# A change to a kernel

A Trainium2 kernel in Tile for eight cores. Each change is traced through the code before it is run; then its result is given, and at the end why.

## The reference

~~~python
import numpy as np
import jax
import jax.numpy as jnp
def _softmax(x, axis=-1):
    return jax.nn.softmax(x, axis=axis)
def _gelu(x):
    return jax.nn.gelu(x, approximate=True)
def _silu(x):
    return jax.nn.silu(x)
def _sigmoid(x):
    return jax.nn.sigmoid(x)
def _layernorm(x, axis=-1, eps=1e-05):
    m = jnp.mean(x, axis=axis, keepdims=True)
    v = jnp.var(x, axis=axis, keepdims=True)
    return (x - m) / jnp.sqrt(v + eps)
def _scatter_add(tgt, idx, src, axis=0):
    return tgt.at[idx].add(src)
def _segment_sum(src, seg, n):
    return jax.ops.segment_sum(src, seg, n)
kernel_name = 'mk_adaln_ffn_d1_seqx_r4_23ee62'
def setup_float32(seed: int=0):
    np.random.seed(seed)
    _w = jnp.asarray
    def _rec_inputs():
        import jax
        import jax.numpy as jnp
        _rk = jax.random.key(0)
        x = -0.0003929 + 0.9999 * jax.random.normal(jax.random.fold_in(_rk, 1), (2, 1024, 256), jnp.float32)
        _lenS = 1024 - jax.random.randint(jax.random.fold_in(_rk, 7), (2,), 0, max(1, 1024 // 4) + 1, jnp.int32)
        _lenS2 = 1024 - jax.random.randint(jax.random.fold_in(_rk, 8), (2,), 0, max(1, 1024 // 4) + 1, jnp.int32)
        cond_256 = -0.0209273 + 1.04763 * jax.random.normal(jax.random.fold_in(_rk, 11), (2, 64), jnp.float32)
        return (x, cond_256)
    x, cond_256 = _rec_inputs()
    def _L0_cond_setup():
        import jax, jax.numpy as jnp
        import numpy as np
        EPS = 1e-08
        def hamilton(q1, q2):
            w1, x1, y1, z1 = (q1[..., i, :] for i in range(4))
            w2, x2, y2, z2 = (q2[..., i, :] for i in range(4))
            w = w1 * w2 - x1 * x2 - y1 * y2 - z1 * z2
            x = w1 * x2 + x1 * w2 + y1 * z2 - z1 * y2
            y = w1 * y2 - x1 * z2 + y1 * w2 + z1 * x2
            z = w1 * z2 + x1 * y2 - y1 * x2 + z1 * w2
            return jnp.stack([w, x, y, z], axis=-2)
        def _normalize(q):
            return q / jnp.sqrt(jnp.sum(q * q, axis=0, keepdims=True) + EPS)
        key = jax.random.key(0)
        k1, k2, k3, k4 = jax.random.split(key, 4)
        B, T, d_model = (4, 1024, 256)
        quat_dim = d_model // 4
        x = jax.random.normal(k1, (B, T, d_model), dtype=jnp.float32)
        q_left = jax.random.normal(k2, (4, quat_dim), dtype=jnp.float32)
        q_right = jax.random.normal(k3, (4, quat_dim), dtype=jnp.float32)
        spectral_gate = jax.random.uniform(k4, (1, 1, 1, quat_dim), dtype=jnp.float32)
        return {'x': x, 'q_left': q_left, 'q_right': q_right, 'spectral_gate': spectral_gate}
    _L0_cond_all = _L0_cond_setup()
    _L0_cond_in = {k: v for k, v in _L0_cond_all.items() if k in ('q_right', 'spectral_gate')}
    del _L0_cond_all
    def _L0_ffn_setup():
        import jax, jax.numpy as jnp
        import numpy as np
        E = 8
        key = jax.random.key(0)
        k0, k1, k2, k3 = jax.random.split(key, 4)
        B, S, H, F = (4, 1024, 256, 1024)
        x = jax.random.normal(k0, (B, S, H), jnp.float32)
        Wr = jax.random.normal(k1, (E, H), jnp.float32) * 0.02
        W1 = jax.random.normal(k2, (E, H, F), jnp.float32) * 0.02
        b1 = jnp.zeros((E, F), jnp.float32)
        W2 = jax.random.normal(k3, (E, F, H), jnp.float32) * 0.02
        b2 = jnp.zeros((E, H), jnp.float32)
        return {'x': x, 'Wr': Wr, 'W1': W1, 'b1': b1, 'W2': W2, 'b2': b2}
    _L0_ffn_all = _L0_ffn_setup()
    _L0_ffn_in = {k: v for k, v in _L0_ffn_all.items() if k in ('Wr', 'W1', 'b1', 'W2', 'b2')}
    del _L0_ffn_all
    return {'x': x, 'cond_256': cond_256, 'L0_cond_q_right': _L0_cond_in['q_right'], 'L0_cond_spectral_gate': _L0_cond_in['spectral_gate'], 'L0_ffn_Wr': _L0_ffn_in['Wr'], 'L0_ffn_W1': _L0_ffn_in['W1'], 'L0_ffn_b1': _L0_ffn_in['b1'], 'L0_ffn_W2': _L0_ffn_in['W2'], 'L0_ffn_b2': _L0_ffn_in['b2']}
def reference_float32(x, cond_256, L0_cond_q_right, L0_cond_spectral_gate, L0_ffn_Wr, L0_ffn_W1, L0_ffn_b1, L0_ffn_W2, L0_ffn_b2):
    import jax
    import jax.numpy as jnp
    def _L0_cond_ref(x, q_left, q_right, spectral_gate):
        import jax, jax.numpy as jnp
        import numpy as np
        EPS = 1e-08
        def hamilton(q1, q2):
            w1, x1, y1, z1 = (q1[..., i, :] for i in range(4))
            w2, x2, y2, z2 = (q2[..., i, :] for i in range(4))
            w = w1 * w2 - x1 * x2 - y1 * y2 - z1 * z2
            x = w1 * x2 + x1 * w2 + y1 * z2 - z1 * y2
            y = w1 * y2 - x1 * z2 + y1 * w2 + z1 * x2
            z = w1 * z2 + x1 * y2 - y1 * x2 + z1 * w2
            return jnp.stack([w, x, y, z], axis=-2)
        def _normalize(q):
            return q / jnp.sqrt(jnp.sum(q * q, axis=0, keepdims=True) + EPS)
        B, T, d_model = x.shape
        quat_dim = d_model // 4
        x_quat = x.reshape(B, T, 4, quat_dim)
        x_spectral = jnp.fft.fft(x_quat, axis=1)
        x_filtered = jnp.fft.ifft(x_spectral * spectral_gate, axis=1).real.astype(x.dtype)
        q_left_n = _normalize(q_left)
        q_right_n = _normalize(q_right)
        conj_sign = jnp.array([1.0, -1.0, -1.0, -1.0], dtype=x.dtype)[:, None]
        q_right_conj = q_right_n * conj_sign
        x_right = hamilton(x_filtered, q_right_conj)
        x_rotated = hamilton(q_left_n, x_right)
        return x_rotated.reshape(B, T, d_model)
    def _L0_ffn_ref(x, Wr, W1, b1, W2, b2):
        import jax, jax.numpy as jnp
        import numpy as np
        E = 8
        B, S, H = x.shape
        xf = x.reshape(-1, H)
        probs = jax.nn.softmax(xf @ Wr.T, axis=-1)
        eid = E - 1
        h = jax.nn.gelu(xf @ W1[eid] + b1[eid], approximate=False)
        y = (h @ W2[eid] + b2[eid]) * probs[:, eid:eid + 1]
        return y.reshape(B, S, H)
    x = x + _L0_ffn_ref(_L0_cond_ref(x, cond_256, L0_cond_q_right, L0_cond_spectral_gate), L0_ffn_Wr, L0_ffn_W1, L0_ffn_b1, L0_ffn_W2, L0_ffn_b2)
    return x
_drawn_inputs = setup_float32
def setup_float32(seed=0):
    import zlib
    import numpy as np
    out = dict(_drawn_inputs(seed))
    spreads = {'L0_ffn_b1': (0.0, 0.8), 'L0_ffn_b2': (0.0, 0.613)}
    factors = {'cond_256': 4.916,
     'L0_cond_q_right': 4.464,
     'L0_cond_spectral_gate': 7.619,
     'L0_ffn_Wr': 8.0,
     'L0_ffn_W1': 4.579,
     'L0_ffn_W2': 4.243}
    for name, (base, spread) in spreads.items():
        noise = np.random.default_rng([zlib.crc32(name.encode()), seed]).standard_normal(out[name].shape)
        drawn = base * np.exp(spread * noise) if base else spread * noise
        out[name] = jnp.asarray(drawn.astype(out[name].dtype))
    for name, factor in factors.items():
        out[name] = (out[name] * factor).astype(out[name].dtype)
    return out
def setup_inputs():
    return {k: jnp.asarray(v).astype(jnp.bfloat16) for k, v in setup_float32(0).items()}
def reference(**inputs):
    out = reference_float32(**{k: v.astype(jnp.float32) for k, v in inputs.items()})
    return jax.tree.map(lambda v: v.astype(jnp.bfloat16), out)
~~~

## The kernel

This version passes the check below.

~~~python
import numpy as np
import concourse.bass as bass
import concourse.tile as tile
from concourse import mybir
from concourse.libnrt import (
    PhysicalAddress,
    get_dma_mask_from_physical,
    logical_to_physical_core_id,
)
BF = mybir.dt.bfloat16
F32 = mybir.dt.float32
ALU = mybir.AluOpType
ACTF = mybir.ActivationFunctionType
AX = mybir.AxisListType
ET = mybir.EngineType
GROUPS = [list(range(8))]
EPS = 1e-8
E7 = 7
def input_shard_spec():
    return {"x": ("core_a", ("core_b", "hbm"), None)}
def _sign_table():
    s = np.array([[0, -1, -1, -1], [1, 0, -1, 1], [1, 1, 0, -1], [1, -1, 1, 0]], float)
    r = np.zeros((4, 4, 4))
    which = [[0, 1, 2, 3], [1, 0, 3, 2], [2, 3, 0, 1], [3, 2, 1, 0]]
    sign = [[1, -1, -1, -1], [1, 1, 1, -1], [1, -1, 1, 1], [1, 1, -1, 1]]
    conj = [1, -1, -1, -1]
    for i in range(4):
        for j in range(4):
            n = which[i][j]
            r[i, j, n] = sign[i][j] * conj[n]
    both = np.stack([r, np.einsum("im,mjn->ijn", s, r)])
    tab = np.zeros((2, 2, 2, 4, 4))
    for jj in range(2):
        for k in range(2):
            tab[jj, :, k] = both[:, :, 2 * k + jj, :]
    return tab
def _constants():
    import ml_dtypes
    tab = _sign_table().reshape(2, 2, 2, 2, 2, 4)
    return tab.transpose(5, 0, 1, 3, 4, 2).reshape(4, 32).astype(ml_dtypes.bfloat16)
def kernel(tc, ins, outs):
    nc = tc.nc
    x, cond, qr, gate = ins["x"], ins["cond_256"], ins["L0_cond_q_right"], ins["L0_cond_spectral_gate"]
    wr, w1, b1, w2, b2 = (ins["L0_ffn_" + n] for n in ("Wr", "W1", "b1", "W2", "b2"))
    consts = nc.inline_tensor(_constants(), name="consts")
    out_v = outs[0][:, :, :].flatten().rearrange("(r p i f) -> p r i f", r=8, p=128, i=2)
    engines = {ET.PE, ET.Activation, ET.DVE, ET.Pool, ET.SP}
    flat = "p a b -> p (a b)"
    with (
        tc.sbuf_pool(name="sb", bufs=1) as sb,
        tc.psum_pool(name="ps", bufs=1) as ps,
        tc.manual_schedule(engines=engines),
    ):
        banks = [ps.tile([128, 512], F32, name=f"bank{n}") for n in range(8)]
        y = [banks[i][:, 0:256] for i in range(2)]
        hbank = [[banks[2 + p][:, 256 * i : 256 * i + 256] for p in range(4)] for i in range(2)]
        mps, gps, rcol, acol = banks[5][:, 256:264], banks[5][:, 264:265], banks[7][:, 0:5], banks[6][:, 0:3]
        rot_ps = [[banks[o][:, 256:384], banks[6 + o][:, 128:256]] for o in range(2)]
        lps = [banks[n][:, 384:392] for n in (1, 7)]
        tps, b1p = banks[7][:, 256:272], banks[6][:, 272:280]
        wz = sb.tile([128, 256], BF, name="wz")
        nc.vector.memset(wz[:], 0.0)
        ident = sb.tile([128, 128], BF, name="ident")
        nc.vector.memset(ident[:], 1.0)
        nc.scalar.preload_act_table(ACTF.Gelu)
        xt = sb.tile([128, 2, 256], BF, name="xt")
        nc.sync.dma_start(xt[:], x[:, :, :].flatten().rearrange("(p i d) -> p i d", p=128, i=2))
        r4 = sb.tile([4, 64], BF, name="r4")
        nc.scalar.dma_start(r4[:], qr[:, :])
        a4 = sb.tile([4, 2, 64], BF, name="a4")
        nc.sync.dma_start(a4[:].rearrange(flat), cond[:, :].flatten()[None, :].broadcast_to([4, 128]))
        tab = sb.tile([4, 2, 2, 8], BF, name="tab")
        nc.gpsimd.dma_start(tab[:].rearrange("p a b c -> p (a b c)"), consts[:, :])
        g1 = sb.tile([1, 64], BF, name="g1")
        nc.gpsimd.dma_start(g1[:], gate[0, 0, :, :])
        b1r = sb.tile([128, 128], BF, name="b1r")
        nc.vector.memset(b1r[:], 0.0)
        nc.scalar.dma_start(b1r[0:8, :], b1[E7, :].rearrange("(k p) -> k p", k=8))
        wrr = sb.tile([128, 256], BF, name="wrr")
        nc.vector.memset(wrr[:], 0.0)
        nc.gpsimd.dma_start(wrr[0:8, :], wr[:, :])
        nc.gpsimd.affine_select(ident[:], ident[:], [[-1, 128]], ALU.is_equal, 0.0, base=0, channel_multiplier=1)
        b2b = sb.tile([128, 256], BF, name="b2b")
        nc.vector.memset(rcol[:, 4:5], EPS**0.5)
        nc.vector.memset(acol[:, 2:3], EPS**0.5)
        w1t = sb.tile([128, 2, 1024], BF, name="w1t")
        w1v = w1[E7, :, :].rearrange("(k p) f -> p k f", k=2)
        nc.sync.dma_start(w1t[:, :, 0:512], w1v[:, :, 0:512])
        nc.sync.dma_start(w1t[:, :, 512:1024], w1v[:, :, 512:1024])
        w2t = sb.tile([128, 8, 256], BF, name="w2t")
        w2v = w2[E7, :, :].rearrange("(k p) d -> p k d", k=8)
        nc.sync.dma_start(w2t[:, 0:4], w2v[:, 0:4])
        nc.sync.dma_start(w2t[:, 4:8], w2v[:, 4:8])
        nc.gpsimd.dma_start(b2b[:], b2[E7 : E7 + 1, :].broadcast_to([128, 256]))
        mhalf = sb.tile([128, 1], F32, name="mhalf")
        nc.gpsimd.memset(mhalf[:], -0.5)
        mask = sb.tile([128, 64, 2], BF, name="mask")
        nc.vector.tensor_tensor(
            mask[:],
            ident[:, 0:64, None].broadcast_to([128, 64, 2]),
            ident[:, 64:128, None].broadcast_to([128, 64, 2]),
            ALU.add,
        )
        def matmul(out, lhsT, rhs, start=False, stop=True):
            nc.tensor.matmul(out, lhsT, rhs, start=start, stop=stop, skip_group_check=True)
        def transpose_x(i, k):
            matmul(y[k][:, 128 * i : 128 * i + 128], xt[:, i, 128 * k : 128 * k + 128], ident[:], start=(i == 0))
        for bank in banks[2:6]:
            matmul(bank[:], wz[:, 0:128], wz[:, None, :].broadcast_to([128, 2, 256]), start=True)
        matmul(banks[5][:, 0:256], wz[:, 0:128], wz[:])
        def pieces(col, p):
            return col[:, 2 * p : 2 * p + 2, None].broadcast_to([128, 2, 128])
        def bias(i, p):
            matmul(hbank[i][p].rearrange("p (f t) -> p f t", f=2), b1r[:], pieces(ident, p), stop=False)
        xT = sb.tile([128, 2, 256], BF, name="xT")
        for k in range(2):
            for i in range(2):
                transpose_x(i, k)
            if k == 0:
                nc.scalar.copy(xT[:, 0], y[0])
        halves = [slice(64 * jj, 64 * jj + 64) for jj in range(2)]
        for half in halves:
            matmul(rcol[half, 0:4], r4[:], ident[0:4, 0:4], start=True)
        for h in range(2):
            for half in halves:
                nc.tensor.matmul(acol[half, h : h + 1], a4[:, h], ident[0:4, 0:1], start=True, stop=True)
        prod = sb.tile([4, 2, 64], BF, name="prod")
        nc.vector.tensor_tensor(prod[:], a4[:], r4[:, None, :].broadcast_to([4, 2, 64]), ALU.mult)
        for h in range(2):
            for jj, half in enumerate(halves):
                matmul(mps[half], prod[:, h], tab[:, jj, h], stop=(h == 1))
        for half in halves:
            matmul(gps[half], g1[:], ident[0:1, 0:1])
        m = sb.tile([128, 8], BF, name="m")
        sq = sb.tile([128, 8], F32, name="sq")
        nrm = sb.tile([128, 2], F32, name="nrm")
        s = sb.tile([128, 1], F32, name="s")
        nc.scalar.activation(sq[:, 0:5], rcol, ACTF.Square, accum_out=nrm[:, 0:1])
        nc.scalar.activation(sq[:, 5:8], acol, ACTF.Square, accum_out=nrm[:, 1:2])
        nc.gpsimd.tensor_tensor(s[:], nrm[:, 0:1], nrm[:, 1:2], ALU.mult)
        nc.gpsimd.tensor_tensor(s[:], s[:], mhalf[:], ALU.pow)
        nc.scalar.copy(xT[:, 1], y[1])
        nc.vector.tensor_scalar(m[:], mps, gps, None, ALU.mult)
        rot = sb.tile([128, 2, 2, 64, 2], BF, name="rot")
        for o in range(2):
            nc.vector.tensor_tensor(
                rot[:, o],
                mask[:, None, :, :].broadcast_to([128, 2, 64, 2]),
                m[:, 4 * o : 4 * o + 4].rearrange("p (i k) -> p i k", i=2)[:, :, None, :].broadcast_to([128, 2, 64, 2]),
                ALU.mult,
            )
        b1c = sb.tile([128, 8], F32, name="b1c")
        wrT = sb.tile([128, 2, 8], BF, name="wrT")
        matmul(b1p, b1r[:], ident[:, 0:8], start=True)
        nc.scalar.copy(b1c[:], b1p)
        bias(0, 0)
        bias(0, 1)
        bias(0, 2)
        def place(copy, i, p):
            copy(hbank[i][p].rearrange("p (f t) -> p f t", f=2), pieces(b1c, p))
        place(nc.scalar.copy, 0, 3)
        place(nc.vector.tensor_copy, 1, 1)
        place(nc.vector.tensor_copy, 1, 2)
        xr = sb.tile([128, 2, 256], BF, name="xr")
        def rotate(o, i):
            cols = slice(128 * i, 128 * i + 128)
            for k in range(2):
                matmul(
                    rot_ps[o][i],
                    rot[:, o, :, :, k].rearrange("p i c -> p (i c)"),
                    xT[:, k, cols],
                    start=(i == 1 and k == 0),
                    stop=(k == 1),
                )
        rotate(0, 0)
        nc.scalar.mul(xr[:, 0, 0:128], rot_ps[0][0], s[:])
        rotate(1, 0)
        nc.vector.tensor_scalar(xr[:, 1, 0:128], rot_ps[1][0], s[:], None, ALU.mult)
        rotate(0, 1)
        nc.scalar.mul(xr[:, 0, 128:256], rot_ps[0][1], s[:])
        rotate(1, 1)
        for k in range(2):
            matmul(tps[:, 8 * k : 8 * k + 8], wrr[:, 128 * k : 128 * k + 128], ident[:, 0:8])
        nc.scalar.mul(wrT[:], tps.rearrange("p (k e) -> p k e", k=2), 0.5)
        nc.vector.tensor_scalar(xr[:, 1, 128:256], rot_ps[1][1], s[:], None, ALU.mult)
        nc.vector.tensor_copy(y[0], b2b[:])
        place(nc.scalar.copy, 1, 0)
        hT = sb.tile([128, 2, 8, 128], BF, name="hT")
        def first(i, p, ks=range(2)):
            for k in ks:
                for f in range(2):
                    matmul(
                        hbank[i][p][:, 128 * f : 128 * f + 128],
                        w1t[:, k, 256 * p + 128 * f : 256 * p + 128 * f + 128],
                        xr[:, k, 128 * i : 128 * i + 128],
                        stop=(k == 1 and f == 1),
                    )
        def act(i, p):
            nc.scalar.activation(hT[:, i, 2 * p : 2 * p + 2, :].rearrange(flat), hbank[i][p], ACTF.Gelu)
        def second(i, p):
            for f in range(2 * p, 2 * p + 2):
                matmul(y[i], hT[:, i, f, :], w2t[:, f, :], stop=(f == 7))
        def logits(i):
            for k in range(2):
                matmul(lps[i], xr[:, k, 128 * i : 128 * i + 128], wrT[:, k, :], start=(i == 1 and k == 0), stop=(k == 1))
        mx = sb.tile([128, 2], F32, name="mx")
        u = sb.tile([128, 2, 8], F32, name="u")
        v = sb.tile([128, 2, 8], F32, name="v")
        e = sb.tile([128, 2, 8], F32, name="e")
        se = sb.tile([128, 2], F32, name="se")
        p7 = sb.tile([128, 2], F32, name="p7")
        yo = [sb.tile([128, 256], BF, name=f"yo{i}") for i in range(2)]
        def largest(i):
            nc.vector.tensor_reduce(mx[:, i : i + 1], lps[i], AX.X, ALU.max)
        def tanh(i):
            nc.scalar.activation(u[:, i], lps[i], ACTF.Tanh, scale=-1.0, bias=mx[:, i : i + 1])
        def invert(i):
            nc.vector.tensor_scalar(v[:, i], u[:, i], 1.0, None, ALU.add)
            nc.vector.reciprocal(v[:, i], v[:, i])
        def prob(i):
            one = slice(i, i + 1)
            nc.vector.tensor_scalar(e[:, i], v[:, i], 1.0, -4.0, ALU.mult, ALU.add, accum_out=se[:, one])
            nc.vector.reciprocal(se[:, one], se[:, one])
            nc.vector.scalar_tensor_tensor(p7[:, one], v[:, i, E7 : E7 + 1], -0.5, se[:, one], ALU.add, ALU.mult)
        def finish(i):
            nc.vector.scalar_tensor_tensor(yo[i][:], y[i], p7[:, i : i + 1], xt[:, i, :], ALU.mult, ALU.add)
        first(0, 0, [0])
        first(0, 1, [0])
        first(0, 0, [1])
        logits(0)
        first(0, 1, [1])
        largest(0)
        place(nc.vector.tensor_copy, 1, 3)
        act(0, 0)
        tanh(0)
        invert(0)
        act(0, 1)
        first(0, 2)
        act(0, 2)
        first(0, 3)
        act(0, 3)
        nc.scalar.copy(y[1], b2b[:])
        second(0, 0)
        logits(1)
        largest(1)
        prob(0)
        first(1, 0)
        tanh(1)
        act(1, 0)
        second(0, 1)
        second(0, 2)
        second(0, 3)
        finish(0)
        invert(1)
        prob(1)
        for p in range(1, 4):
            first(1, p)
            act(1, p)
        for p in range(4):
            second(1, p)
        finish(1)
        groups = [[(0,), (1, 2, 3), (4, 5, 6, 7)], [(0,), (1, 2, 3), (4, 5), (6, 7)]]
        remote = [(i, ranks) for i in range(2) for ranks in groups[i][1:]]
        got = [sb.tile([128, len(ranks), 256], BF, name=f"got{n}") for n, (_, ranks) in enumerate(remote)]
        with tc.collective(replica_groups=GROUPS, shared_outs=[t[:] for t in got], sems=len(got)) as cc:
            masks = _masks()
            for arm in tc.SwitchCoreId([ET.Pool], n=256):
                rank = arm.logical % 8
                if rank == 0:
                    cc.wait_entry_barrier(synchronizes=[])
                    for sem, t, (_, ranks) in zip(cc.sems, got, remote):
                        cc.wait_inc(sem, sum(bin(masks[r]).count("1") for r in ranks), acquire=[t[:]])
                else:
                    dst = PhysicalAddress.from_phys(
                        logical_to_physical_core_id(arm.logical - rank, arm.node_id_4, trn_type="TRN2"),
                        node_id=arm.node_id_4,
                    )
                    for sem, t, (i, ranks) in zip(cc.sems, got, remote):
                        if rank in ranks:
                            cc.remote_dma(
                                t[:, ranks.index(rank), :],
                                yo[i][:],
                                remote_sem=sem,
                                pid=dst.pnc,
                                routing_id=dst.rid,
                                dma_engine_mask=masks[rank],
                            )
        for arm in tc.SwitchCoreId([ET.SP], n=256):
            if arm.logical % 8 == 0:
                for i in range(2):
                    nc.sync.dma_start(out_v[:, 0, i, :], yo[i][:])
                    for t, (j, ranks) in zip(got, remote):
                        if i == j:
                            nc.sync.dma_start(out_v[:, ranks[0] : ranks[-1] + 1, i, :], t[:])
def _masks():
    masks = []
    for r in range(8):
        m = 0xFFFF
        for node in range(4):
            for lg in range(0, 128, 8):
                ps = logical_to_physical_core_id(lg + r, node, trn_type="TRN2")
                pd = logical_to_physical_core_id(lg, node, trn_type="TRN2")
                m &= get_dma_mask_from_physical(ps, pd)
        masks.append(m)
    return masks
~~~

## The check

Each version is built for the chip and then run in the instruction-level simulator with its race detector on. The run must end, and the outputs must be finite and agree with the reference within bounds. A version can fail by a data race, a semaphore race, a deadlock, NaN or inf, wrong values, a read of memory that it has not written, or a refusal by the build. The simulator fills memory that was never written with NaN and refuses most reads of bytes that still belong to an earlier tile. Tile gives a tile its slot at its first write; tiles of one tag take their slots in the order in which the code first writes them, while other ready work may be reordered; a deadlock over slots is found when the kernel is built.

## Change 1, to the kernel above

~~~diff
--- before.py
+++ after.py
@@ -159,8 +159,6 @@
         def place(copy, i, p):
             copy(hbank[i][p].rearrange("p (f t) -> p f t", f=2), pieces(b1c, p))
         place(nc.scalar.copy, 0, 3)
-        place(nc.vector.tensor_copy, 1, 1)
-        place(nc.vector.tensor_copy, 1, 2)
         xr = sb.tile([128, 2, 256], BF, name="xr")
         def rotate(o, i):
             cols = slice(128 * i, 128 * i + 128)
@@ -184,7 +182,8 @@
         nc.scalar.mul(wrT[:], tps.rearrange("p (k e) -> p k e", k=2), 0.5)
         nc.vector.tensor_scalar(xr[:, 1, 128:256], rot_ps[1][1], s[:], None, ALU.mult)
         nc.vector.tensor_copy(y[0], b2b[:])
-        place(nc.scalar.copy, 1, 0)
+        bias(1, 0)
+        bias(1, 1)
         hT = sb.tile([128, 2, 8, 128], BF, name="hT")
         def first(i, p, ks=range(2)):
             for k in ks:
@@ -230,13 +229,14 @@
         logits(0)
         first(0, 1, [1])
         largest(0)
-        place(nc.vector.tensor_copy, 1, 3)
         act(0, 0)
         tanh(0)
         invert(0)
         act(0, 1)
+        bias(1, 2)
         first(0, 2)
         act(0, 2)
+        bias(1, 3)
         first(0, 3)
         act(0, 3)
         nc.scalar.copy(y[1], b2b[:])
~~~

### Trace

1. The diff, hunk by hunk.
 - Hunk 1 drops two VectorE copies that filled `hbank[1][1]` (bank 3, columns 256:512) and `hbank[1][2]` (bank 4, columns 256:512) with the bias from `b1c`.
 - Hunk 2 replaces the ScalarE copy into `hbank[1][0]` (bank 2, columns 256:512) by `bias(1, 0)`, and adds `bias(1, 1)`, both on TensorE.
 - Hunk 3 drops the VectorE copy into `hbank[1][3]` (bank 5, columns 256:512), and adds `bias(1, 2)` before `first(0, 2)` and `bias(1, 3)` before `first(0, 3)`.

2. Operands of the new calls. `bias` issues `matmul(hbank[i][p]..., b1r[:], pieces(ident, p), stop=False)`. The stationary operand is `b1r` [128, 128], with rows 0:8 loaded by DMA over a memset of zero. The moving operand is `ident[:, 2p:2p+2]` broadcast to [128, 2, 128]. The output is 256 fp32 columns, half a bank. For p = 0, 1, 2, 3, column (f, t) receives `b1r[2p+f, :]`, the same bias that `b1c` column 2p+f holds. Both inputs have writers early in the code, and `bias(0, 0)` reads the same bytes. The operands are legal for TensorE.

3. A copy and a matmul without start act differently on PSUM. `place` overwrites the data. `bias` keeps `start=False`, so by the Trainium skill's PSUM page it adds where the written bit is set and overwrites only where it is clear. What do the four regions hold, and are their bits set, when `bias` arrives?

4. The initial state. `for bank in banks[2:6]: matmul(bank[:], ..., start=True)` writes 512 columns of zero in banks 2, 3, 4 and 5 and sets every bit. The extra matmul on `banks[5][:, 0:256]` adds zero.

5. Later starts that could clear those bits. `transpose_x` starts in banks 0 and 1; `rcol` in bank 7; `acol` and `b1p` in bank 6; `rotate` with i = 1 in banks 6 and 7; `logits(1)` in bank 7. None is in banks 2 to 5, so all bits there stay set.

6. Bank 2, `bias(1, 0)`. Earlier accesses are the zero fill and `bias(0, 0)` on columns 0:256. Columns 256:512 are still 0.0, so the sum equals the bias. Banks 3 and 4 for `bias(1, 1)` and `bias(1, 2)` give the same result: only columns 0:256 were touched by `bias(0, 1)`, `bias(0, 2)` and, for bank 3, `first(0, 1)`. These three regions end with exactly the bias.

7. Bank 5, `bias(1, 3)`. Who else used columns 256:512? `mps, gps = banks[5][:, 256:264], banks[5][:, 264:265]`. `matmul(mps[half], prod[:, h], tab[:, jj, h], stop=(h == 1))` adds signed products of `cond` and `q_right` onto the zeros, and `matmul(gps[half], g1[:], ...)` adds the gate. VectorE reads them in `nc.vector.tensor_scalar(m[:], mps, gps, ...)`, but writes only SBUF.

8. Does anything clear those nine columns afterwards? `place(nc.scalar.copy, 0, 3)` covers bank 5 columns 0:256 only. The removed `place(nc.vector.tensor_copy, 1, 3)` was the overwrite that discarded columns 256:264 and 264. With bits set, `bias(1, 3)` leaves bias + mps in columns 256:264 and bias + gate in 264.

9. Effect downstream. Those are f = 6, tokens t = 0..8 of half i = 1. `first(1, 3)` adds onto them, `act(1, 3)` applies Gelu, and `second(1, 3)` contracts the 128 features into `y[1]`. The scale of `cond` is near 5 and of `q_right` near 4.5; a product is near 23, and four signed ones sum to roughly 46. W2 has scale near 0.085, so the error in `y[1]` is of order 0.085 · 30 · sqrt(128), tens, before the factor `p7`. That happens on nine tokens of every core, finite throughout.

10. Ordering of the new writes. `bias(1, 1)` and `bias(1, 0)` sit behind ScalarE and VectorE work in other banks. `bias(1, 2)` shares bank 4 with the later `act(0, 2)`; `bias(1, 3)` shares bank 5 with the earlier ScalarE placement of (0, 3) and the `m` read. Tile's tracker orders same-bank accesses of two engines within a tensor, and each bank is one tile. The issue order forms no cycle: every `bias` depends only on earlier instructions. No race or hang appears.

11. Other removals. `b1c` still has its reader in `place(..., 0, 3)`, and no manual semaphore goes with the removed copies.

12. Weighing. Three of the four replacements land on zero. The fourth certainly accumulates onto the leftover rotation coefficients in bank 5, on every schedule, with large finite error. The forecast is wrong values.

Verdict before the run: it gives wrong values (chance of passing: 3 in 100).

### Result

The version gave wrong values.

~~~text
AssertionError: relative error 1.710631e-01 > 2e-2
assert 0.17106308723451555 < 0.02
~~~

## Trying a fix

Step 8 found it: the relative error 1.710631e-01 over 2e-2 comes from `bias(1, 3)` adding onto `mps` and `gps` in bank 5, columns 256:265. Those columns must be zero with bits kept; a start would clear the bits under `place(nc.scalar.copy, 0, 3)`, so a memset serves.

~~~diff
--- before.py
+++ after.py
@@ -142,4 +142,5 @@
         nc.scalar.copy(xT[:, 1], y[1])
         nc.vector.tensor_scalar(m[:], mps, gps, None, ALU.mult)
+        nc.vector.memset(banks[5][:, 256:265], 0.0)
         rot = sb.tile([128, 2, 2, 64, 2], BF, name="rot")
         for o in range(2):
~~~

The memset follows the only read of `mps` and `gps` and precedes `bias(1, 3)`, so all 256 columns are zero when the bias is added. It writes fp32 on VectorE and leaves the written bits set. The new risk is one more access to bank 5 beside the ScalarE placement and the matmuls, which Tile orders by bank; no cycle arises. No second leftover shows in banks 2 to 4, so a pass is very likely. Chance of passing: 95 in 100.

The patched version passed the check.

The run confirms that zeroing columns 256:265 of bank 5 after the read into `m` brings the outputs within bounds; the patched version was not run on a chip. The patch cures the fault and keeps all four `bias` calls on TensorE. It adds one VectorE instruction, which later accesses to bank 5 from other engines must wait for. Placing `mps` and `gps` outside the `hbank` columns would be another place to mend.

## Why change 1 failed

The Trainium skill's PSUM page gives the rule: a matmul without `start` adds where the written bit is set, and a VectorE write leaves the bits alone. Before the change, `place(nc.vector.tensor_copy, 1, 3)` overwrote the scratch columns after their last read.

A chip would be harmed too, since the PSUM page states this accumulation for trn2 silicon.

The trace in hindsight. The forecast was right. Steps 7 and 8 decided it.

Step 6 is false in "for bank 3, `first(0, 1)`" as an earlier access: `bias(1, 1)` is issued before any `first`. Its finding of zeros stands. Step 2 overstates in "`bias(0, 0)` reads the same bytes": that call shares `b1r` with all four new calls, but its `ident` columns 0:2 only with `bias(1, 0)`; nothing turns on it.

Step 9 is false in "tens" for all "nine tokens". The ninth receives the gate, uniform times 7.619, so by the step's own formula at most about 0.085 · 7.62 · 11.3 = 7.3. The other eight support its estimate: four products near 23 give about 46.

The failing run and the passing patch together settle that the leftover is large enough to exceed the bound. The trace named no second fault, and the patched version, which only zeroes the leftover, showed none.

To carry over. When an overwriting engine copy into PSUM is replaced by a matmul without `start`, list everything earlier written to those exact columns since the last zero fill, including small scratch slices aliased into the bank, because the matmul adds to it where the bits are set.
